# A change to a kernel

A Trainium2 kernel in raw Bass. Each change is traced through the code before it is run; then its result is given, and at the end why.

## The inputs

From the reference program:

~~~python
kernel_name = 'mk_decoder_postln_d4_seqx_r8_32d529'
~~~

The reference program's inputs, by name, type and shape:

~~~text
x: float32 [4, 256, 128]
ctx_1024: float32 [4, 256, 128]
mask_Bx1xSxS2_ik1: int32 [4, 1, 256, 256]
L0_attn_A_log: float32 [128, 16]
L0_attn_W_xdt: float32 [64, 128]
L0_attn_b_xdt: float32 [64]
L0_attn_W_dt: float32 [128, 64]
L0_attn_b_dt: float32 [128]
L0_attn_W_B: float32 [16, 128]
L0_attn_b_B: float32 [16]
L0_attn_W_C: float32 [16, 128]
L0_attn_b_C: float32 [16]
L0_attn_D: float32 [128]
L0_xattn_Wq: float32 [128, 128]
L0_xattn_bq: float32 [128]
L0_xattn_Wk: float32 [128, 128]
L0_xattn_bk: float32 [128]
L0_xattn_Wv: float32 [128, 128]
L0_xattn_bv: float32 [128]
L0_xattn_Wo: float32 [128, 128]
L0_xattn_bo: float32 [128]
L0_ffn_qw: float32 [128, 128]
L0_ffn_qb: float32 [128]
L0_ffn_kw: float32 [128, 32]
L0_ffn_kb: float32 [32]
L0_ffn_vw: float32 [128, 32]
L0_ffn_vb: float32 [32]
L0_ffn_ow: float32 [128, 128]
L0_ffn_ob: float32 [128]
L0_ffn_gate_w: float32 [128, 8]
L0_ffn_w1: float32 [8, 128, 256]
L0_ffn_w2: float32 [8, 256, 128]
L0_ffn_norm1_w: float32 [128]
L0_ffn_norm2_w: float32 [128]
L1_attn_weight: float32 [2048, 128]
L1_xattn_w_q: float32 [128, 128]
L1_xattn_w_k: float32 [128, 128]
L1_xattn_w_v: float32 [128, 128]
L1_xattn_w_o: float32 [128, 128]
L1_ffn_Wg: float32 [128, 8]
L1_ffn_bg: float32 [8]
L1_ffn_W1: float32 [8, 128, 256]
L1_ffn_b1: float32 [8, 256]
L1_ffn_W2: float32 [8, 256, 128]
L1_ffn_b2: float32 [8, 128]
L2_attn_w_qkv: float32 [128, 384]
L2_attn_b_qkv: float32 [384]
L2_attn_w_out: float32 [128, 128]
L2_attn_b_out: float32 [128]
L2_xattn_adj: float32 [256, 256]
L2_xattn_Wq: float32 [128, 128]
L2_xattn_bq: float32 [128]
L2_xattn_Wk: float32 [128, 128]
L2_xattn_bk: float32 [128]
L2_xattn_Wv: float32 [128, 128]
L2_xattn_bv: float32 [128]
L2_xattn_Wo: float32 [128, 128]
L2_xattn_bo: float32 [128]
L2_ffn_gate_w: float32 [8, 128]
L2_ffn_w1: float32 [8, 512, 128]
L2_ffn_w2: float32 [8, 128, 512]
L2_ffn_w3: float32 [8, 512, 128]
L3_attn_Wq: float32 [128, 1024]
L3_attn_Wk: float32 [128, 1024]
L3_attn_Wv: float32 [128, 1024]
L3_attn_Wo: float32 [1024, 128]
L3_attn_Kq: float32 [16, 64, 64]
L3_attn_Kk: float32 [16, 64, 64]
L3_xattn_Wq: float32 [128, 128]
L3_xattn_Wkv: float32 [16, 128]
L3_xattn_Wc: float32 [128, 128]
L3_ffn_Wr: float32 [128, 8]
L3_ffn_br: float32 [8]
L3_ffn_W1: float32 [8, 128, 256]
L3_ffn_b1: float32 [8, 256]
L3_ffn_W2: float32 [8, 256, 128]
L3_ffn_b2: float32 [8, 128]
~~~

## The kernel

This version passes the check below. Parts that the changes do not touch are left out, as marked.

~~~python
from collections import deque
from contextlib import ExitStack
import concourse.bass as bass
from concourse import mybir
B, S, D = 4, 256, 128
NH, DH = 16, 8
NT = B * S
TPB = S // 128
NTT = NT // 128
NE = 8
SCALE = float(DH) ** -0.5
NEG = -1e30
CAPACITY = int(1.25 * NT * 2 / NE)
LN_EPS = 1e-5
RMS_EPS = 1e-6
NSTATE, DT_RANK = 16, 64
NSCAN = 3
DISPATCHED = 2
BY_PE = 2
NBLOCK, NGROUP, PER_GROUP = 15, 5, 3
HD, FD = 64, 64
PART_ROWS = ((slice(0, 3), slice(3, 6, 2), slice(4, 5)), (slice(0, 1), slice(1, 6, 4), slice(2, 5)))
ROWS_K = 6 * DH
SHIFT_ROW = ROWS_K
ROWS_ALL = ROWS_K + 2
NPAIR = NH // 2
HALF = NPAIR // 2
NBUF_P = 8
NBUF_L = 8
NFEAT = 5
NEARLY = 7
NROWS = 3
SLOT_HEAD = [s // 2 + NPAIR * (s % 2) for s in range(NH)]
VALUE_HEAD = [SLOT_HEAD[8 * r + 4 * half + j] for half in range(2) for r in range(2) for j in range(4)]
OUT_HEAD = [SLOT_HEAD[8 * r + 4 * half + j] for r in range(2) for j in range(4) for half in range(2)]
CROSS = (0, 3, 5)
BIASED = {0: 0, 1: 1, 4: 2, 5: 3}
SELF_WIDE = 2
CAUSAL = 4
MASKED = 5
GATHERED = 6
SUBLAYERS = [("mamba", 0), ("attn", 0), ("attn", 1), ("moe", 0), ("attn", 2), ("attn", 3), ("moe", 1),
             ("attn", 4), ("attn", 5), ("moe", 2), ("linear", 0), ("attn", 6), ("moe", 3)]
SUB_OF = {x: s for s, x in enumerate(SUBLAYERS)}
LAST = len(SUBLAYERS) - 1
RMS_SUBLAYERS = (2, 3)
MOE_F = (256, 256, 512, 256)
PE, ACT, DVE, POOL, SP = range(5)
COST = {
# ... lines 50 to 70 left out
LANDING = {"SC": 2.2, "BL": 2.5, "YS": 2.2, "YG": 2.2, "RL": 2.1, "ROWS": 4.2, "SHIFT": 3.2, "GB": 2.2, "GL": 2.5, "LD": 2.5, "LW": 4.0}
KB_PER_US = 400.0
KB = {"RH": 256, "RL": 512, "ROWS": 768, "SHIFT": 8, "GB": 8, "GL": 256, "BL": 192, "YS": 192, "LW": 1024,
      ("LD", "w"): 2048, ("LD", "part"): 2048, ("LD", "wide"): 1024, ("LD", "mask"): 1536, ("LD", "mask2"): 512, ("LD", "mask3"): 512, ("LD", "lin"): 2048,
      ("LD", "select"): 576, ("LD", "ctx"): 128, ("LD", "zero"): 1920}
HOP = 0.2
NARROW = ("LB", "SM", "P2", "MT", "MB", "MC")
TO_NARROW, TO_WIDE = 0.09, 0.04
PIPE = 0.2
FILL, FILL_OVER, FILL_ONE = 0.9, 0.3, 0.22
LOOK_BACK, ENOUGH = 3.4, 0.85
TABLE = {"P2": "exp", "LF": "exp", "DZ": "exp", "MX": "exp", "DL": "exp"}
TABLE_LOAD = 1.4
# ... lines 84 to 105 left out
def table(st):
    if st[0] == "MH":
        return ("gelu", "gelu", None, None)[st[1]]
    if st[0] == "DH":
        return "silu"
    if st[:2] == ("GATE", 1):
        return "exp"
    return TABLE.get(st[0])
def finish_steps(s, b):
    steps = [("STAT", s, b)]
    if SUBLAYERS[s] == ("moe", 0):
        steps.append(("STAT2", s, b))
    steps.append(("NORM", s, b))
    if s != LAST:
        steps.append(("XT", s, b))
    return steps
def weighing(a, b, g):
    return ("PV" if g % 2 else "PA", a, b, g // 2)
def expert_units(m):
    return [(e, f) for e in range(NE) for f in range(MOE_F[m] // 256)]
UNITS = [(0, 0), (0, 1), (0, 2), (0, 3), (1, 0), (1, 1), (1, 2), (1, 3),
# ... lines 127 to 129 left out
def attention_behind(s):
    return SUBLAYERS[s + 1][1] if s < LAST and SUBLAYERS[s + 1][0] == "attn" and SUBLAYERS[s + 1][1] in BIASED else None
# ... lines 132 to 147 left out
        chain = []
# ... lines 149 to 188 left out
    def x_of(s, b):
        return [("XT", s - 1, b)] if s else []
    def at(n):
        return UNITS[n]
    def narrow_before(n):
        n -= 1
        while n >= 0 and at(n)[0] == SELF_WIDE:
            n -= 1
        return [at(n)] if n >= 0 else []
    def out_read(n):
        if n < 0:
            return []
        return [("STAT", SUB_OF[("attn", SELF_WIDE)], at(n)[1])] if at(n)[0] == SELF_WIDE else [("OT", *at(n))]
    def routed_before(m, b, back):
        order = [(m, b) for m in range(4) for b in range(B) if m != DISPATCHED]
        i = order.index((m, b)) - back
        return order[i] if i >= 0 else None
    def unit_before(m, b, u, back):
        units = expert_units(m)
        i = b * len(units) + units.index(u) - back
        return (m, i // len(units), *units[i % len(units)]) if i >= 0 else None
# ... lines 210 to 283 left out
        before = routed_before(m, b, 2)
# ... lines 285 to 287 left out
        before = routed_before(m, b, 1)
# ... lines 289 to 352 left out
        before = ([("SM", MASKED, b - 1, NPAIR - 1)] if way == 0 else [("P2", MASKED, b - 1, NPAIR - 1)]) if b else []
# ... lines 354 to 356 left out
        before = unit_before(m, b, (e, f), 8)
# ... lines 358 to 367 left out
        before = routed_before(m, b, 2)
# ... lines 369 to 430 left out
SYMBOLS = "abcdefghijklmnopqrstuvwxyzABCDEFGHIJKLMNOPQRSTUVW"
ORDER = (
# ... lines 433 to 455 left out
def kbytes(st):
    return KB.get(st[0], KB.get(st[:2], 0))
# ... lines 458 to 467 left out
        st = queues[j][heads[j]]
# ... lines 469 to 507 left out
PSUM_STEPS = ("SM", "P2", "PA", "ZV", "Z", "V", "QK", "MT", "OT", "OX", "Y", "XT", "GATE", "RANK", "GB", "DT", "DZ", "BC", "MY", "MB", "MC", "MN", "MH", "BI", "YT",
              "SLOT", "BT", "DH", "DG", "DX", "DO",
              "GQ", "GS", "GT", "GM", "LC", "LV", "LF", "LT", "LA", "LO", "LN", "LB", "LY", "FILL")
def stat_source(st):
    kind, a = SUBLAYERS[st[1]]
    return ({"mamba": "MY", "linear": "LY", "moe": "YT", "attn": "Y"}[kind],) + ((a,) if kind in ("moe", "attn") else ()) + (st[2],)
def released_by(st):
    if st[0] == "YC":
        return ("BI", *st[1:])
    if st[0] == "PV":
        return ("PA", *st[1:])
    if st[0] == "MY":
        return ("MN", st[1])
    if st[0] == "LR":
        return ("LN", *st[1:])
    if st[0] == "STAT" and SUBLAYERS[st[1]] not in (("attn", SELF_WIDE), ("moe", DISPATCHED)):
        return stat_source(st)
    return None
HELD_FOR = ("PA", "LN", "MN", "BI", "MY", "Y", "LY", "YT")
WIDE_STEPS = {"SM": 2, "P2": 2}
def banks_of(st):
    return WIDE_STEPS.get(st[0], 1)
def decoder(nc, I, scratch, gate_rows_out, lin_out, slots_in, slots_out, out):
    fp32, bf16, u32, i32 = mybir.dt.float32, mybir.dt.bfloat16, mybir.dt.uint32, mybir.dt.int32
    ALU, ACT, AX = mybir.AluOpType, mybir.ActivationFunctionType, mybir.AxisListType
# ... lines 533 to 535 left out
    for st in steps:
# ... lines 537 to 541 left out
        if st[0] in PSUM_STEPS:
# ... lines 543 to 545 left out
    with ExitStack() as ctx:
        def sb(name, shape, dt=fp32):
            return ctx.enter_context(nc.sbuf_tensor(name, shape, dt))
        def sem(name):
            return ctx.enter_context(nc.semaphore(name))
        bank = [ctx.enter_context(nc.psum_tensor(f"bank{i}", [128, 512], fp32)) for i in range(8)]
        def psum(st, j=0):
            return bank[place[st, j]]
        x_tok = sb("x_tok", [128, NTT, D])
        xT = sb("xT", [128, NT])
        ctxT = sb("ctxT", [128, NT])
        res = sb("res", [128, B, TPB, D])
# ... lines 558 to 566 left out
        QKR = sb("QKR", [128, NROWS, 2, NPAIR, S], bf16)
        V = sb("V", [128, 2, TPB, NH, 32])
# ... lines 569 to 571 left out
        P = sb("P", [128, NBUF_P, TPB * S])
# ... lines 573 to 577 left out
        ident = sb("ident", [128, 128])
        identb = sb("identb", [128, 128], bf16)
        not_yet = sb("not_yet", [128, S + 128])
        earlier = sb("earlier", [128, 128])
        ones = sb("ones", [128, 128])
        iota = sb("iota", [128, S])
        gate_w = sb("gate_w", [128, 4, NE])
# ... lines 585 to 601 left out
        rank = sb("rank", [128, TPB, NE])
        pick = sb("pick", [128, 32], bf16)
        gT = sb("gT", [NE, 2, S])
        memT = sb("memT", [128, S])
        ctx_tok = sb("ctx_tok", [128, TPB, D])
        def carve(kb, *shape):
            n = 1
            for k in shape:
                n *= k
            v = room[:, int(kb * 256):int(kb * 256) + n]
            if len(shape) > 1:
                names = " ".join(f"a{i}" for i in range(len(shape)))
                v = v.rearrange(f"p ({names}) -> p {names}", **{f"a{i}": k for i, k in enumerate(shape)})
            return v
# ... lines 616 to 641 left out
        ZW = D + 2
# ... lines 643 to 647 left out
        def features(i):
            if i >= NEARLY:
                return le[:, (i - NEARLY) % NFEAT]
            if i < 4:
                flat = P[:, 2 * i:2 * i + 2, :].rearrange("p n s -> p (n s)")
            else:
                flat = QKR[:, i - 4, 0].rearrange("p i s -> p (i s)").bitcast(fp32)
            return flat.rearrange("p (h a f) -> p h a f", a=2, f=FD)
        lv, select, one_of, den = carve(52, TPB, NH, HD), carve(60, 8, 128), carve(64, 5, 32), carve(65, S)
# ... lines 657 to 662 left out
        def weight(a, j):
            if a == SELF_WIDE and j < 2:
                return by_dim
            return wA[:, 4 * a + j - (0 if a < SELF_WIDE else 2 if (a, j) == (SELF_WIDE, 2) else 3), :]
        one_col = sb("one_col", [128, 1])
        clipped, masked = sem("clipped"), sem("masked")
        lmax_v = sb("lmax", [128, 8, 2])
        lden = sb("lden", [128, 2, NH])
        filled = {k: sem(f"{k}_filled") for k in PSUM_STEPS if k not in ("MN", "LN", "BI", "FILL", "GT", "GM")}
        read = {k: sem(f"{k}_read") for k in PSUM_STEPS if k not in ("FILL", "GT", "GM")}
        for x in (filled, read):
            x["GT"] = x["GM"] = x["GQ"]
        filled["MA"] = sem("MA_filled")
        filled["MO"], filled["LM"], filled["PV"] = sem("MO_filled"), sem("LM_filled"), sem("PV_filled")
        den_done, den_part, den_rest = sem("den_done"), sem("den_part"), sem("den_rest")
        lin_stored, lin_loaded = sem("lin_stored"), sem("lin_loaded")
        consts = sem("consts")
        rows_split = sem("rows_split")
        side_in = sem("side_in")
        loaded, mamba_in = sem("loaded"), sem("mamba_in")
        rows_stored_to = [sem("rows_stored_to0"), sem("rows_stored_to1")]
        rem_done, mid_done, split_done, rows_in = sem("rem_done"), sem("mid_done"), sem("split_done"), [sem(f"rows_in{i}") for i in range(NROWS)]
        shift_in = [[sem(f"shift_in{i}_{h}") for h in range(2)] for i in range(NROWS)]
        mask_more = [sem("mask2_in"), sem("mask3_in")]
        experts_in, EXPERTS_IN = sem("experts_in"), (32, 64, 112, 144)
        shift_done, bias_sum, bias_split = sem("shift_done"), sem("bias_sum"), sem("bias_split")
        first_max = sem("first_max")
        stat_done, rstd_done, norm_done, residual_done = sem("stat_done"), sem("rstd_done"), sem("norm_done"), sem("residual_done")
        dve_chain, act_chain, pool_chain = sem("dve_chain"), sem("act_chain"), sem("pool_chain")
        dz_act, dz_dve, abar_done, scan_done, gated_done, state_out = (
            sem("dz_act"), sem("dz_dve"), sem("abar_done"), sem("scan_done"), sem("gated_done"), sem("state_out"))
        top_done, gate_exp, gates_done, ranked = sem("top_done"), sem("gate_exp"), sem("gates_done"), sem("ranked")
        rows_stored, gb_in, scaled = [sem("rows_stored0"), sem("rows_stored1")], [sem(f"gb_in{k}") for k in range(4)], sem("scaled")
        slots_done = sem("slots_done")
        scattered, blocks_in, blocks_out = sem("scattered"), [sem(f"blocks_in{i}") for i in range(2)], [sem(f"blocks_out{i}") for i in range(2)]
        back_in = [sem(f"back_in{i}") for i in range(2)]
        lexp_done, lsum_done, lfeat_done, out_done = (
            sem("lexp_done"), sem("lsum_done"), sem("lfeat_done"), sem("out_done"))
        units = [st for st in steps if st[0] == "QK"]
        unit = {(st[1], st[2]): i for i, st in enumerate(units)}
        exps = [(st, p) for st in steps if st[0] == "P2" for p in range(2)]
        exp_no = {(*st[1:3], st[3] + NPAIR * p): i + 1 for i, (st, p) in enumerate(exps)}
        def weighs(n):
            (_, a, b, i), p = exps[n]
            return ("ZV", b, i + NPAIR * p) if a == SELF_WIDE else weighing(a, b, i // 2)
        def last_scores(n):
            return ("P2", units[n][1], units[n][2], NPAIR - 1)
        STATS = [st for st in steps if st[0] in ("STAT", "STAT2")]
# ... lines 711 to 714 left out
        def scaled_by(eng, m, b, e):
            eng.wait_ge(scaled, scale_no[("HG", m, b, e, 0)])
        def slot_of(b, e):
            return (b * NE + e) % 8
        def slot_free(eng, m, b, e):
            before = b * NE + e - 8
            if before >= 0:
                full(eng, ("MO", m, before // NE, before % NE, 0))
        def block_no(st):
            return NBLOCK * st[1] + st[2]
        def block_at(i):
            return i // NBLOCK, i % NBLOCK
        def group_no(st):
            return NGROUP * st[1] + st[2]
        def last_unit(m):
            return (NE - 1, MOE_F[m] // 256 - 1)
        def finished(eng, st):
            eng.wait_ge(read[st[0]], emptied.get(st, banks_of(st) * count[st]))
        def full(eng, st):
            eng.wait_ge(filled[st[0]], banks_of(st) * count[st])
        split_maxima = [st for st in steps if st[0] == "SM" and st[1] in (CAUSAL, MASKED)]
        def causal_before(st, p):
            return 2 * split_maxima.index(st) + p + 1
        def sides(n):
            return 1 if units[n][1] == SELF_WIDE else 2
        def sides_before(n):
            return sum(sides(i) for i in range(n))
        def head_no(st, p):
            return 2 * (count[st] - 1) + p + 1
        block = ctx.enter_context(nc.Block())
        N_MAMBA, N_LIN = 2, 3
        N_LOADED0 = 10
        @block.sync
        def _(sp):
            def load(dst, name, to):
                sp.dma_start(dst, I[name]).then_inc(to, 16)
            load(xT[:, :], "xT", mamba_in)
            load(small, "scan_w", mamba_in)
            load(ctxT[:, :], "ctxT", loaded)
            load(wA[:, :, :], "w_attn", loaded)
            load(by_dim, "by_dim", loaded)
            load(bqk[:, :, :], "b_qk", loaded)
            load(bvo[:, :, :, :], "b_vo", loaded)
            load(gate_w[:, :, :], "gate_w", loaded)
            load(gate_b[:, :, :], "gate_b", loaded)
            load(b1[:, :, :, :], "b1", loaded)
            load(b2[:, :, :], "b2", loaded)
            load(norm_w[:, :, :], "norm_w", loaded)
            for i in range(2):
                load(lraw_w[64 * i:64 * i + 64, :, :, :], f"lin_w{i}", lin_loaded)
            load(lraw_k, "lin_k", lin_loaded)
            load(w1s[0], "w1_0", experts_in)
            load(w2s[0], "w2_0", experts_in)
            def store(n, q, part):
                rows = scratch[n % 2, q, PART_ROWS[q][part]].rearrange("r p t -> p r t")
                sp.dma_start(rows, (parts[:, n % 2, 0, 2 - part, :] if q >= sides(n) else parts[:, n % 2, q, part, :]).unsqueeze(1).to_broadcast([128, rows.shape[1], S])).then_inc(rows_stored_to[n % 2], 16)
            def store_last(n):
                at = scratch[n % 2, 0, PART_ROWS[0][2].start]
                to_keys = 6 + PART_ROWS[1][0].start - PART_ROWS[0][2].start
                rows = bass.AP(at.tensor, at.offset, [[S, 128], [to_keys * 128 * S, 2], [1, S]])
                if sides(n) == 1:
                    x = parts[:, n % 2, 0, 2, :].unsqueeze(1).to_broadcast([128, 2, S])
                else:
                    x = parts[:, n % 2].rearrange("p q w t -> p (q w) t")[:, 2:4, :]
                sp.dma_start(rows, x).then_inc(rows_stored_to[n % 2], 16)
            for st in steps:
                if st[0] == "RH":
                    n = unit[st[1:]]
                    finished(sp, ("QK", *st[1:]))
                    if n >= 2:
                        sp.wait_ge(rows_in[(n - 2) % NROWS], 64 * ((n - 2) // NROWS + 1))
                    store(n, 0, 0)
                    store(n, 1, 2)
                elif st[0] == "RL":
                    n = unit[st[1:]]
                    sp.wait_ge(mid_done, sides_before(n + 1))
                    store(n, 0, 1)
                    store(n, 1, 1)
                    sp.wait_ge(split_done, sides_before(n + 1))
                    store_last(n)
                elif st[0] == "ROWS":
                    n = unit[st[1:]]
                    sp.wait_ge(rows_stored_to[n % 2], 80 * (n // 2 + 1))
                    if n >= NROWS:
                        full(sp, last_scores(n - NROWS))
                        if st[1] == GATHERED:
                            sp.wait_ge(filled["LT"], 2 * NEARLY)
                    else:
                        sp.wait_ge(consts, 2)
                    for q in range(2):
                        for p in range(2):
                            sp.dma_start(QKR[64 * p:64 * p + ROWS_K, n % NROWS, q, :, :],
                                         scratch[n % 2, q, :, 64 * p:64 * p + 64, :].rearrange("r (d h) t -> r d h t", d=DH)).then_inc(rows_in[n % NROWS], 16)
                elif st[0] == "SHIFT":
                    _, a, b, h = st
                    n = unit[(a, b)]
                    finished(sp, ("MT", a, b, h))
                    for p in range(2):
                        row = 64 * p + SHIFT_ROW
                        sp.dma_start(QKR[row:row + 2, n % NROWS, 0, HALF * h:HALF * (h + 1), :], msT[NPAIR * p:NPAIR * (p + 1), n % 2, h, :]).then_inc(shift_in[n % NROWS][h], 16)
                elif st[0] == "LW":
                    finished(sp, ("LC", 1, 1))
                    sp.dma_start(lin_out, lraw).then_inc(lin_stored, 16)
                elif st[0] == "GB":
                    _, m, b = st
                    finished(sp, st)
                    sp.dma_start(gate_rows_out[b], gT[:, b % 2, :]).then_inc(rows_stored[b % 2], 16)
                elif st == ("LD", "zero"):
# ... lines 823 to 850 left out
                elif st == ("LD", "wide"):
                    full(sp, ("MY", B - 1))
                    load(wide_w, "wide_w", side_in)
                elif st[:2] == ("LD", "w"):
                    m = st[2]
                    if m == 3:
                        full(sp, ("LA", B - 1, NH - 1))
                        sp.wait_ge(filled["LT"], count[("LT", 1, B - 1, TPB - 1, 1, 1)])
                        full(sp, ("LO", B - 1, 7))
                        load(w1s[m], f"w1_{m}", experts_in)
                    load(w2s[m], f"w2_{m}", experts_in)
                elif st[:2] == ("LD", "part"):
                    m = st[2]
                    if st[3]:
                        load(w3, "w3_2", experts_in)
                    else:
                        full(sp, ("MO", m - 1, B - 1, *last_unit(m - 1)))
                        if m == DISPATCHED:
                            full(sp, ("ZV", B - 1, NH - 1))
                            sp.wait_ge(norm_done, max(count[("NORM", SUB_OF[("moe", 0)], b)] for b in range(B)))
                        load(w1s[m], f"w1_{m}", experts_in)
                elif st == ("LD", "mask"):
                    full(sp, ("ZV", B - 1, NH - 1))
                    load(adj, "adj", side_in)
                    load(mask[:, 0], "mask0", side_in)
                    load(mask[:, 1], "mask1", side_in)
                elif st[0] == "LD" and st[1] in ("mask2", "mask3"):
                    b = int(st[1][4]) - 2
                    sp.wait_ge(bias_sum, max(count[("BIAS", b, way)] for way in range(2)))
                    load(mask[:, b], st[1], mask_more[b])
                elif st == ("LD", "lin"):
                    sp.wait_ge(read["P2"], 2 * count[("P2", MASKED, B - 1, NPAIR - 1)])
                    sp.wait_ge(lin_stored, 16)
                    sp.wait_ge(lin_loaded, 16 * N_LIN + 32)
                    load(lw[:, 2, :], "lin_v", lin_loaded)
                    load(lw[:, 3, :], "lin_o", lin_loaded)
                    sp.dma_start(lw[:, 0:2, :], lin_out).then_inc(lin_loaded, 16)
                elif st == ("LD", "select"):
                    full(sp, ("DO", 1, NBLOCK - 1))
                    load(select, "select", lin_loaded)
                    load(one_of, "one_of", lin_loaded)
                elif st[:2] == ("LD", "ctx"):
                    b = st[2]
                    if b:
                        full(sp, ("GM", b - 1))
                    sp.dma_start(ctx_tok[:, :, :], I["ctx"][:, TPB * b:TPB * (b + 1), :]).then_inc(side_in, 16)
                elif st[0] == "NORM" and st[1] == LAST:
                    b = st[2]
                    sp.wait_ge(norm_done, count[st])
                    sp.dma_start(out[b].rearrange("(t p) d -> p t d", p=128),
                                 x_tok[:, TPB * b:TPB * (b + 1), :]).then_inc(out_done, 16)
            sp.wait_ge(out_done, 16 * B)
        def wide_sum(b):
            return og[:, unit[(SELF_WIDE, b)] % 2, 0, :].rearrange("p (t d) -> p t d", d=D)
        @block.tensor
        def _(pe):
            def src(a, b):
                if a == GATHERED:
                    return memT[:, :]
                return (ctxT if a in CROSS else xT)[:, b * S:(b + 1) * S]
            def wait_x(s, b):
                if s:
                    finished(pe, ("XT", s - 1, b))
            pe.wait_ge(consts, 1)
            pe.wait_ge(mamba_in, 16 * N_MAMBA)
            for st in steps:
                k = st[0]
                if k in PSUM_STEPS:
                    for j in range(banks_of(st)):
                        if held[st, j] and held[st, j][0][0] != "FILL":
                            old, nth = held[st, j]
                            pe.wait_ge(read[old[0]], emptied.get(old, banks_of(old) * (count[old] - 1) + nth + 1))
                    bk = psum(st)
                last = None
                if k == "FILL":
                    for _ in range(st[2]):
                        nc.tensor.matmul(bk[:, :], identb[:, :], identb[:, :].unsqueeze(1).to_broadcast([128, 4, 128]), start=True, stop=True, skip_group_check=True)
                elif k == "DT":
                    last = nc.tensor.matmul(bk[0:DT_RANK, 0:S], wx_dt[:, :], xT[:, S * st[1]:S * (st[1] + 1)], start=True, stop=True)
                elif k == "DZ":
                    finished(pe, ("DT", st[1]))
                    last = nc.tensor.matmul(bk[:, 0:S], w_dt[0:DT_RANK, :], xdt[0:DT_RANK, S * st[1]:S * (st[1] + 1)], start=True, stop=True)
                elif k == "BC":
                    last = nc.tensor.matmul(bk[0:96, 0:S], wBC, xT[:, S * st[1]:S * (st[1] + 1)], start=True, stop=True)
                elif k in ("MB", "MC"):
                    _, n, b = st
                    pe.wait_ge(rows_split, b + 1)
                    row = n + NSTATE * int(k == "MC")
                    last = nc.tensor.matmul(bk[:, 0:S], pick[0:96, row:row + 1].to_broadcast([96, 128]), row_parts[:, S * b:S * (b + 1)], start=True, stop=True)
                elif k == "MA":
                    _, n, b = st
                    pe.wait_ge(gated_done, count[st])
                    last = nc.tensor.matmul(psum(("MN", b))[:, 0:S], ident[:, :], gc[:, (count[st] - 1) % NSCAN, :], start=(n == 0), stop=(n == NSTATE - 1), skip_group_check=True)
                elif k == "MY":
                    b = st[1]
                    pe.wait_ge(state_out, b + 1)
                    for t in range(TPB):
                        last = nc.tensor.transpose(bk[:, t * 128:(t + 1) * 128], yacc[:, b * S + t * 128:b * S + (t + 1) * 128], ident[:, :])
                elif k == "XT":
                    _, s, b = st
                    pe.wait_ge(norm_done, count[("NORM", s, b)])
                    for t in range(TPB):
                        last = nc.tensor.transpose(bk[:, t * 128:(t + 1) * 128], x_tok[:, TPB * b + t, :], ident[:, :])
                elif k == "GQ":
                    b = st[1]
                    wait_x(SUB_OF[("attn", GATHERED)], b)
                    last = nc.tensor.matmul(bk[:, 0:S], weight(SELF_WIDE, 2), xT[:, b * S:(b + 1) * S], start=True, stop=True)
                elif k == "GS":
                    _, b, t = st
# ... lines 960 to 973 left out
                elif k == "QK":
                    _, a, b = st
                    if unit[(a, b)] == 0:
                        pe.wait_ge(loaded, 16 * N_LOADED0)
                    wait_x(SUB_OF[("attn", a)], b)
                    if a == GATHERED:
                        finished(pe, ("GM", b))
                    for j, x in enumerate((xT[:, b * S:(b + 1) * S], src(a, b))[:sides(unit[(a, b)])]):
                        w = weight(a, j)
                        last = nc.tensor.matmul(bk[:, j * S:(j + 1) * S], w, x, start=True, stop=True)
# ... lines 984 to 991 left out
                elif k == "Z":
                    _, b, i = st
                    pe.wait_ge(side_in, 16)
                    wait_x(SUB_OF[("attn", SELF_WIDE)], b)
                    x = xT[:, b * S + (i // 4) * 128:b * S + (i // 4 + 1) * 128]
                    last = nc.tensor.matmul(bk[:, :], x, wide_w[:, 512 * (i % 4):512 * (i % 4 + 1)], start=True, stop=True)
                elif k == "SM":
                    _, a, b, i = st
                    n = unit[(a, b)]
                    buf = n % NROWS
                    if i == 0:
                        pe.wait_ge(rows_in[buf], 64 * (n // NROWS + 1))
                    for t in range(TPB):
                        nk = (t + 1) * 128 if a == CAUSAL else S
                        for p in range(2):
                            rows = slice(64 * p, 64 * p + ROWS_K)
                            last = nc.tensor.matmul(psum(st, p)[:, t * S:t * S + nk], QKR[rows, buf, 0, i, t * 128:(t + 1) * 128], QKR[rows, buf, 1, i, 0:nk],
                                                    start=True, stop=True, skip_group_check=True)
                            if t == TPB - 1 and p == 0:
                                last.then_inc(filled[k], 1)
                elif k == "MT":
# ... lines 1013 to 1015 left out
                    for t in range(TPB):
                        last = nc.tensor.matmul(bk[0:NH, t * 128:(t + 1) * 128], ms[:, n % 2, h, t, :], identb[:, :], start=True, stop=True)
                elif k == "P2":
                    _, a, b, i = st
                    n = unit[(a, b)]
                    buf = n % NROWS
                    if i % HALF == 0:
                        pe.wait_ge(shift_in[buf][i // HALF], 32 * (n // NROWS + 1))
                    if a == MASKED:
                        pe.wait_ge(bias_split, b + 1)
                        for p in range(BY_PE):
                            for w in range(3):
                                nc.tensor.matmul(psum(st, p)[:, :], identb[:, :], bias_parts[:, w, :], start=(w == 0), stop=False, skip_group_check=True)
                    for t in range(TPB):
                        q0 = t * 128 if a == CAUSAL else 0
                        for p in range(2):
                            rows = slice(64 * p, 64 * p + ROWS_ALL)
                            last = nc.tensor.matmul(psum(st, p)[:, t * S:t * S + S - q0], QKR[rows, buf, 1, i, t * 128:(t + 1) * 128], QKR[rows, buf, 0, i, q0:S],
                                                    start=not (a == MASKED and p < BY_PE), stop=True, skip_group_check=True)
                            if t == TPB - 1 and p == 0:
                                last.then_inc(filled[k], 1)
# ... lines 1037 to 1078 left out
                elif k == "GATE":
                    _, m, b = st
                    wait_x(SUB_OF[("moe", m)], b)
                    for t in range(TPB):
                        last = nc.tensor.matmul(bk[:, t * NE:(t + 1) * NE], xT[:, b * S + t * 128:b * S + (t + 1) * 128], gate_w[:, m, :], start=True, stop=True)
                elif k == "RANK":
                    _, m, b = st
                    pe.wait_ge(gates_done, count[("GATE", 0, b)])
                    flat = chosen[:, TPB * b:TPB * (b + 1), :].rearrange("p t e -> p (t e)")
                    nc.tensor.matmul(bk[:, 0:TPB * NE], earlier[:, :], flat, start=True, stop=True)
                    last = nc.tensor.matmul(bk[:, TPB * NE:2 * TPB * NE], ones[:, :], flat, start=True, stop=True)
                elif k == "GB":
                    _, m, b = st
# ... lines 1092 to 1219 left out
        def _(act):
            chain = [0]
            def link(ins):
                chain[0] += 1
                ins.then_inc(act_chain, 1)
                act.wait_ge(act_chain, chain[0])
            nc.scalar.preload_act_table_set("natural_log_exp_and_others")
            act.wait_ge(mamba_in, 16 * N_MAMBA)
            link(nc.scalar.activation(negA[:, :], negA[:, :], ACT.Exp))
            link(nc.scalar.mul(negA[:, :], negA[:, :], -1.0))
            for st in steps:
# ... lines 1231 to 1243 left out
                elif k == "DL":
                    c = slice(S * st[1], S * (st[1] + 1))
                    nc.scalar.activation(softp[:, c], softp[:, c], ACT.Ln, bias=one_col[:, 0:1]).then_inc(dz_act, 1)
                elif k == "MX":
                    _, n, b = st
# ... lines 1249 to 1260 left out
                elif k == "XT":
                    _, s, b = st
                    full(act, st)
                    nc.scalar.copy(xT[:, b * S:(b + 1) * S], bk[:, 0:S]).then_inc(read[k], 1)
                elif k == "GQ":
                    full(act, st)
# ... lines 1267 to 1285 left out
                elif k == "QK":
# ... lines 1287 to 1289 left out
                    if n == 0:
                        act.wait_ge(loaded, 16 * N_LOADED0)
                    if n >= 2:
                        act.wait_ge(split_done, sides_before(n - 1))
# ... lines 1294 to 1304 left out
                elif k == "Z":
# ... lines 1306 to 1309 left out
                    else:
                        act.wait_ge(consts, 3)
                    nc.scalar.copy(Z[:, b % 2, i // 4, 4 * (i % 4):4 * (i % 4) + 4, 0:D], bk[:, :].rearrange("p (h d) -> p h d", d=D)).then_inc(read[k], 1)
                elif k == "MT":
# ... lines 1314 to 1316 left out
                    if n >= 2:
                        act.wait_ge(shift_in[(n - 2) % NROWS][h], 32 * ((n - 2) // NROWS + 1))
                    nc.scalar.copy(msT[:, n % 2, h, :], bk[0:NH, 0:S]).then_inc(read[k], 1)
                elif k == "P2":
# ... lines 1321 to 1452 left out
                elif k == "LO":
                    _, b, g = st
                    full(act, st)
                    if b:
                        full(act, ("LY", b - 1))
                    else:
                        full(act, ("OT", MASKED, B - 1))
                    nc.scalar.copy(loT[:, g, :], bk[:, 0:S]).then_inc(read[k], 1)
        @block.gpsimd
        def _(pool):
            chain = [0]
            def link(ins):
                chain[0] += 1
                ins.then_inc(pool_chain, 1)
                pool.wait_ge(pool_chain, chain[0])
            for m in (ident, identb):
                link(nc.gpsimd.memset(m[:, :], 0.0))
                link(nc.gpsimd.affine_select(out=m[:, :], in_=m[:, :], compare_op=ALU.not_equal, fill=1.0, base=0, pattern=[[-1, 128]], channel_multiplier=1))
            nc.gpsimd.memset(ones[:, :], 1.0).then_inc(pool_chain, 1)
            nc.gpsimd.memset(one_col[:, :], 1.0).then_inc(pool_chain, 1)
            chain[0] += 2
            link(nc.gpsimd.memset(minus_half[:, :], -0.5))
            link(nc.gpsimd.memset(earlier[:, :], 1.0))
            link(nc.gpsimd.affine_select(out=earlier[:, :], in_=earlier[:, :], compare_op=ALU.is_ge, fill=0.0, base=-1, pattern=[[1, 128]], channel_multiplier=-1))
            link(nc.gpsimd.memset(not_yet[:, :], 0.0))
            diagonals = not_yet[:, :].rearrange("p (x s) -> p x s", s=128)[:, 0:3:2, :]
            link(nc.gpsimd.affine_select(out=diagonals, in_=diagonals, compare_op=ALU.is_ge, fill=NEG, base=0, pattern=[[0, 2], [-1, 128]], channel_multiplier=1))
            link(nc.gpsimd.iota(iota_i[:, :], pattern=[[1, S]], base=0, channel_multiplier=0))
            link(nc.gpsimd.tensor_tensor(pick[:, :], identb[:, 0:32], identb[:, 32:64], ALU.add))
            link(nc.gpsimd.tensor_tensor(pick[:, :], pick[:, :], identb[:, 64:96], ALU.add))
            nc.gpsimd.tensor_copy(iota[:, :], iota_i[:, :]).then_inc(consts, 1)
            nc.gpsimd.memset(QKR[:, :, 1], -1.0).then_inc(consts, 1)
            for st in steps:
                k = st[0]
                if k == "ME":
                    i = count[st]
                    finished(pool, ("MC", *st[1:]))
                    pool.wait_ge(scan_done, i)
                    if i > NSCAN:
                        pool.wait_ge(filled["MA"], i - NSCAN)
                    at = (i - 1) % NSCAN
                    nc.gpsimd.tensor_tensor(gc[:, at, :], hs[:, at, :], cs[:, at, :], ALU.mult).then_inc(gated_done, 1)
                elif k == "MS":
                    _, a, b, h = st
                    n = unit[(a, b)]
                    finished(pool, ("SM", a, b, HALF * h + HALF - 1))
                    if a in (CAUSAL, MASKED):
                        pool.wait_ge(first_max, causal_before(("SM", a, b, HALF * h + HALF - 1), 1))
                    if n >= 2:
                        full(pool, ("MT", units[n - 2][1], units[n - 2][2], h))
                    top_of = mx[:, n % 2].rearrange("p t (q i) -> p t q i", q=2)[:, :, :, HALF * h:HALF * (h + 1)]
                    hi, low = (ms[:, n % 2, h].rearrange("p t (q w i) -> p t q w i", q=2, w=2)[:, :, :, w, :] for w in range(2))
                    link(nc.gpsimd.tensor_copy(hi, top_of))
                    nc.gpsimd.tensor_tensor(low, top_of, hi, ALU.subtract).then_inc(shift_done, 1)
                elif k == "BP":
                    b = st[1]
                    pool.wait_ge(bias_sum, count[("BIAS", b, 1)])
                    if b:
                        full(pool, ("P2", MASKED, b - 1, NPAIR - 1))
                    else:
                        full(pool, ("MO", 1, B - 1, *last_unit(1)))
                    link(nc.gpsimd.tensor_copy(bias_parts[:, 0, :], biasf[:, 1, :]))
                    link(nc.gpsimd.tensor_tensor(bias_rest, biasf[:, 1, :], bias_parts[:, 0, :], ALU.subtract))
                    link(nc.gpsimd.tensor_copy(bias_parts[:, 1, :], bias_rest))
                    nc.gpsimd.tensor_tensor(bias_parts[:, 2, :], bias_rest, bias_parts[:, 1, :], ALU.subtract).then_inc(bias_split, 1)
                elif k == "LR":
                    b = st[1]
                    if b == 0:
                        pool.wait_ge(lin_loaded, 16 * N_LIN + 80 + 32)
                        link(nc.gpsimd.tensor_copy(chosen_rows, select))
                    for part in range(2):
                        pool.wait_ge(den_part, 2 * b + part + 1)
                        nc.gpsimd.tensor_tensor(den_parts if part else den[:, :], den[:, :], den_near, ALU.subtract).then_inc(den_rest, 1)
                elif k == "CM":
                    for p in range(2):
                        e = head_no(("P2", *st[1:]), p)
                        pool.wait_ge(read["P2"], e)
                        diagonals = P[:, (e - 1) % NBUF_P, 0:S + 128].rearrange("p (x s) -> p x s", s=128)[:, 0:3:2, :]
                        nc.gpsimd.affine_select(out=diagonals, in_=diagonals, compare_op=ALU.is_ge, fill=0.0, base=0,
                                                pattern=[[0, 2], [1, 128]], channel_multiplier=-1).then_inc(masked, 1)
                elif k == "SC":
                    _, pair, t = st
                    pool.wait_ge(lin_loaded, 16 * N_LIN + 32)
                    pool.wait_ge(slots_done, 2 * pair + 1)
                    if pair:
                        pool.wait_ge(scattered, 16 * 4 * TPB)
                    for w in range(2):
                        at = 8 * pair + 2 * t + w
                        nc.gpsimd.indirect_dma_start(slots_in[pair], bass.IndirectOffsetOnAxis(ap=slot_at[:, at:at + 1], axis=0),
                                                     x_tok[:, 2 * TPB * pair + t, :], None).then_inc(scattered, 16)
                elif k == "YG":
                    _, pair, t = st
                    for r in range(2):
                        pool.wait_ge(blocks_out[r], 16 * sum(i % 2 == r for i in range(NGROUP * (pair + 1))))
                    if pair:
                        pool.wait_ge(stat_done, stat_no[("STAT", SUB_OF[("moe", DISPATCHED)], t // TPB)])
                    else:
                        pool.wait_ge(split_done, sides_before(unit[(MASKED, B - 1)] + 1))
                    for w in range(2):
                        at = 8 * pair + 2 * t + w
                        nc.gpsimd.indirect_dma_start(back[:, t, w, :], None, slots_out[pair],
                                                     bass.IndirectOffsetOnAxis(ap=slot_at[:, at:at + 1], axis=0)).then_inc(back_in[t // TPB], 16)
                elif k == "XB":
                    _, s, b = st
                    if count[st] == 1:
                        pool.wait_ge(loaded, 16 * N_LOADED0)
                    full(pool, ("XT", s, b))
                    x, a = x_tok[:, TPB * b:TPB * (b + 1), :], attention_behind(s)
                    if a == 1:
                        link(nc.gpsimd.tensor_copy(x_before[:, TPB * b:TPB * (b + 1), :], x))
                    nc.gpsimd.tensor_tensor(x, x, bvo[:, BIASED[a], 1:2, :].to_broadcast([128, TPB, D]), ALU.add).then_inc(residual_done, 1)
                elif k in ("STAT", "STAT2"):
                    _, s, b = st
                    no = stat_no[st]
                    rms = k == "STAT" and SUBLAYERS[s] in (("attn", 1), ("moe", 0))
                    pool.wait_ge(stat_done, no)
                    link(nc.gpsimd.tensor_scalar(rstd[:, b, :], mv[:, b, :, 1], RMS_EPS if rms else LN_EPS, None, ALU.add))
                    nc.gpsimd.tensor_tensor(rstd[:, b, :], rstd[:, b, :], minus_half[:, :], ALU.pow).then_inc(rstd_done, 1)
                elif k == "SPLIT":
                    _, a, b = st
                    n = unit[(a, b)]
                    finished(pool, ("QK", a, b))
                    if n >= 2:
                        pool.wait_ge(rows_stored_to[n % 2], 80 * (n // 2))
                    for q in range(sides(n)):
                        x = qk32[:, n % 2, q, :]
                        nc.gpsimd.tensor_tensor(x, x, parts[:, n % 2, q, 2 * q, :], ALU.subtract).then_inc(rem_done, 1)
                    for q in range(sides(n)):
                        pool.wait_ge(mid_done, sides_before(n) + q + 1)
                        nc.gpsimd.tensor_tensor(parts[:, n % 2, q, 2 - 2 * q, :], qk32[:, n % 2, q, :], parts[:, n % 2, q, 1, :], ALU.subtract).then_inc(split_done, 1)
                elif st == ("Z", 0, 0):
                    full(pool, ("MY", B - 1))
                    nc.gpsimd.memset(Z[:, :, :, :, D:D + 1].rearrange("p b t h o -> p (b t h o)"), 1.0).then_inc(consts, 1)
                elif k == "LS":
                    i = count[st]
                    pool.wait_ge(lsum_done, i)
                    x = features(i - 1).rearrange("p h a f -> p (h a) f")
                    nc.gpsimd.tensor_tensor(x, x, lden[:, (i - 1) % 2].unsqueeze(2).to_broadcast([128, 16, FD]), ALU.mult).then_inc(lfeat_done, 1)
                elif k == "LA":
                    i = count[st]
                    finished(pool, st)
                    diagonals = P[:, (i - 1) % NBUF_L, 0:S + 128].rearrange("p (x s) -> p x s", s=128)[:, 0:3:2, :]
                    nc.gpsimd.affine_select(out=diagonals, in_=diagonals, compare_op=ALU.is_ge, fill=0.0, base=0,
                                            pattern=[[0, 2], [1, 128]], channel_multiplier=-1).then_inc(masked, 1)
        @block.vector
        def _(dve):
            chain = [0]
            def link(ins):
                chain[0] += 1
                ins.then_inc(dve_chain, 1)
                dve.wait_ge(dve_chain, chain[0])
            V_ = nc.vector
            link(V_.memset(V[:, :, :, :, :], 0.0))
            for half in range(2):
                link(V_.memset(V[:, :, :, 8 * half:8 * half + 8, 16 * half + DH:16 * half + DH + 1], 1.0))
            dve.wait_ge(mamba_in, 16 * N_MAMBA)
            def statistics(src, b, rms):
                for t in range(TPB):
                    V_.bn_stats(stats[:, t, :], src[:, t, :]).then_inc(dve_chain, 1)
                chain[0] += TPB
                dve.wait_ge(dve_chain, chain[0])
                for t in range(TPB):
                    last = V_.bn_aggr(mv[:, b, t, :], stats[:, t, :])
                    if rms or t < TPB - 1:
                        last.then_inc(dve_chain, 1)
                        chain[0] += 1
                if rms:
                    dve.wait_ge(dve_chain, chain[0])
                    for t in range(TPB):
                        last = V_.scalar_tensor_tensor(out=mv[:, b, t, 1:2], in0=mv[:, b, t, 0:1], scalar=mv[:, b, t, 0:1],
                                                       in1=mv[:, b, t, 1:2], op0=ALU.mult, op1=ALU.add)
                        if t < TPB - 1:
                            last.then_inc(dve_chain, 1)
                            chain[0] += 1
                last.then_inc(stat_done, 1)
            for st in steps:
                k = st[0]
                bk = psum(st) if k in PSUM_STEPS else None
                if k == "BC":
                    c = slice(S * st[1], S * (st[1] + 1))
                    full(dve, st)
# ... lines 1634 to 1640 left out
                elif k == "DL":
                    c = slice(S * st[1], S * (st[1] + 1))
                    dve.wait_ge(dz_act, st[1] + 1)
                    link(V_.scalar_tensor_tensor(out=dt[:, c], in0=zb[:, c], scalar=0.0, in1=softp[:, c], op0=ALU.max, op1=ALU.add))
                    V_.tensor_tensor(dtu[:, c], dt[:, c], xT[:, c], ALU.mult).then_inc(dz_dve, 1)
                    dve.wait_ge(dz_dve, st[1] + 1)
                elif k == "MB":
# ... lines 1648 to 1657 left out
                elif k == "MY":
                    b = st[1]
                    c = slice(b * S, (b + 1) * S)
                    dve.wait_ge(filled["MA"], NSTATE * (b + 1))
                    V_.scalar_tensor_tensor(out=yacc[:, c], in0=xT[:, c], scalar=vecs[:, 1:2], in1=psum(("MN", b))[:, 0:S], op0=ALU.mult, op1=ALU.add).then_inc(read["MN"], 1)
                    dve.wait_ge(read["MN"], b + 1)
                    V_.tensor_tensor(yacc[:, c], yacc[:, c], xT[:, c], ALU.add).then_inc(state_out, 1)
                elif k == "STAT":
                    _, s, b = st
# ... lines 1667 to 1699 left out
                elif k == "STAT2":
# ... lines 1701 to 1705 left out
                    link(V_.tensor_tensor(res[:, b], res[:, b], x_before[:, TPB * b:TPB * (b + 1), :], ALU.add))
                    statistics(res[:, b], b, False)
                elif k == "NORM":
                    _, s, b = st
# ... lines 1710 to 1944 left out
def kernel(**inputs):
# ... lines 1946 to 1952 left out
    def tokens(a):
        return a.reshape(NTT, 128, D).transpose(1, 0, 2)
    def all_heads(a, n):
        return np.repeat(a.reshape(a.shape[:-1] + (n, DH)), NH // n, axis=-2).reshape(a.shape[:-1] + (D,))
# ... lines 1957 to 1979 left out
    def by_dim(a):
        return np.swapaxes(a.reshape(a.shape[:-1] + (2, NPAIR, DH)), -1, -2).reshape(a.shape)
    def by_head(a, order):
        return a.reshape(a.shape[:-1] + (NH, DH))[..., order, :].reshape(a.shape)
# ... lines 1984 to 1986 left out
    def both_ways(a):
        pair = np.stack([a, np.swapaxes(a, -1, -2)], axis=-3)
        pair = pair.reshape(pair.shape[:-2] + (TPB, 128, S))
        return np.moveaxis(pair, -2, 0).reshape((128,) + pair.shape[:-3] + (TPB * S,))
# ... lines 1991 to 1996 left out
    def up(a):
        return a.transpose(1, 0, 2)
    def down(a):
        return a.reshape(NE, -1, 128, D).transpose(2, 0, 1, 3)
    def rows(a):
        return np.broadcast_to(a[None], (128,) + a.shape)
# ... lines 2003 to 2013 left out
    scan_w[:, 192:288] = np.tile(np.concatenate([w["L0_attn_W_B"].T, w["L0_attn_W_C"].T], axis=1), (1, 3))
    scan_w[:, 288:304] = w["L0_attn_A_log"]
    scan_w[:, 304], scan_w[:, 305], scan_w[0:DT_RANK, 306] = w["L0_attn_b_dt"], w["L0_attn_D"], w["L0_attn_b_xdt"]
    scan_w[0:96, 307] = np.tile(np.concatenate([w["L0_attn_b_B"], w["L0_attn_b_C"]]), 3)
# ... lines 2018 to 2041 left out
    ins = {k: nc.dram_tensor(f"in_{k}", a.shape, mybir.dt.from_np(a.dtype), kind="ExternalInput").ap() for k, a in arrays.items()}
    out = nc.dram_tensor("out", (B, S, D), mybir.dt.float32, kind="ExternalOutput").ap()
    scratch = nc.dram_tensor("split_rows", (2, 2, 6, 128, S), mybir.dt.bfloat16, kind="Internal").ap()
    gate_rows_out = nc.dram_tensor("gate_rows", (B, NE, S), mybir.dt.float32, kind="Internal").ap()
    lin_out = nc.dram_tensor("linear_weights", (128, 2, 1024), mybir.dt.float32, kind="Internal").ap()
    slots_in, slots_out = ([nc.dram_tensor(f"{name}{i}", (128 * NBLOCK, D), mybir.dt.float32, kind="Internal").ap() for i in range(2)] for name in ("slots_in", "slots_out"))
# ... lines 2048 to 2051 left out
~~~

## The check

Each version is built for the chip and then run in the instruction-level simulator with its race detector on. The run must end, and the outputs must be finite and agree with the reference within bounds. A version can fail by a data race, a semaphore race, a deadlock, NaN or inf, wrong values, a read of memory that it has not written, or a refusal by the build. The simulator fills memory that was never written with NaN and refuses most reads of bytes that still belong to an earlier tile. The race detector takes semaphore waits and drains, with what follows from them, as order. Queue order serves between TensorE's matmuls and transposes, except in the row-tile case below; on another engine it does not order a compute instruction's write after an earlier compute instruction's read, whatever the distance. It also counts as data races, when nothing orders them, two engines on one PSUM bank and 32-partition quadrant, reads included; two matmuls from different row tiles of one tiling mode into one bank and quadrant; and two Pool instructions in which different Q7 cores both read or both write the same 16 partitions, the cores being counted from each operand's start partition. A wait on an engine's compute instruction covers its earlier compute instructions. Most reads of SBUF or PSUM bytes last written under another tensor's name are refused, padding included.

## Change 1, to the kernel above

~~~diff
--- before.py
+++ after.py
@@ -679,7 +679,7 @@
         consts = sem("consts")
         rows_split = sem("rows_split")
         side_in = sem("side_in")
-        loaded, mamba_in = sem("loaded"), sem("mamba_in")
+        loaded, mamba_in, others_in, first_rows_set = sem("loaded"), sem("mamba_in"), sem("others_in"), sem("first_rows_set")
         rows_stored_to = [sem("rows_stored_to0"), sem("rows_stored_to1")]
         rem_done, mid_done, split_done, rows_in = sem("rem_done"), sem("mid_done"), sem("split_done"), [sem(f"rows_in{i}") for i in range(NROWS)]
         shift_in = [[sem(f"shift_in{i}_{h}") for h in range(2)] for i in range(NROWS)]
@@ -748,8 +748,9 @@
         def _(sp):
             def load(dst, name, to):
                 sp.dma_start(dst, I[name]).then_inc(to, 16)
-            load(xT[:, :], "xT", mamba_in)
+            sp.dma_start(xT[:, 0:S], I["xT"][:, 0:S]).then_inc(mamba_in, 16)
             load(small, "scan_w", mamba_in)
+            sp.dma_start(xT[:, S:], I["xT"][:, S:]).then_inc(others_in, 16)
             load(ctxT[:, :], "ctxT", loaded)
             load(wA[:, :, :], "w_attn", loaded)
             load(by_dim, "by_dim", loaded)
@@ -801,6 +802,7 @@
                             sp.wait_ge(filled["LT"], 2 * NEARLY)
                     else:
                         sp.wait_ge(consts, 2)
+                        sp.wait_ge(first_rows_set, 1)
                     for q in range(2):
                         for p in range(2):
                             sp.dma_start(QKR[64 * p:64 * p + ROWS_K, n % NROWS, q, :, :],
@@ -911,10 +913,13 @@
             def wait_x(s, b):
                 if s:
                     finished(pe, ("XT", s - 1, b))
-            pe.wait_ge(consts, 1)
             pe.wait_ge(mamba_in, 16 * N_MAMBA)
+            begun = False
             for st in steps:
                 k = st[0]
+                if not begun and k not in ("DT", "BC"):
+                    pe.wait_ge(consts, 1)
+                    begun = True
                 if k in PSUM_STEPS:
                     for j in range(banks_of(st)):
                         if held[st, j] and held[st, j][0][0] != "FILL":
@@ -926,11 +931,15 @@
                     for _ in range(st[2]):
                         nc.tensor.matmul(bk[:, :], identb[:, :], identb[:, :].unsqueeze(1).to_broadcast([128, 4, 128]), start=True, stop=True, skip_group_check=True)
                 elif k == "DT":
+                    if st[1]:
+                        pe.wait_ge(others_in, 16)
                     last = nc.tensor.matmul(bk[0:DT_RANK, 0:S], wx_dt[:, :], xT[:, S * st[1]:S * (st[1] + 1)], start=True, stop=True)
                 elif k == "DZ":
                     finished(pe, ("DT", st[1]))
                     last = nc.tensor.matmul(bk[:, 0:S], w_dt[0:DT_RANK, :], xdt[0:DT_RANK, S * st[1]:S * (st[1] + 1)], start=True, stop=True)
                 elif k == "BC":
+                    if st[1]:
+                        pe.wait_ge(others_in, 16)
                     last = nc.tensor.matmul(bk[0:96, 0:S], wBC, xT[:, S * st[1]:S * (st[1] + 1)], start=True, stop=True)
                 elif k in ("MB", "MC"):
                     _, n, b = st
@@ -1468,6 +1477,10 @@
             for m in (ident, identb):
                 link(nc.gpsimd.memset(m[:, :], 0.0))
                 link(nc.gpsimd.affine_select(out=m[:, :], in_=m[:, :], compare_op=ALU.not_equal, fill=1.0, base=0, pattern=[[-1, 128]], channel_multiplier=1))
+            link(nc.gpsimd.tensor_tensor(pick[:, :], identb[:, 0:32], identb[:, 32:64], ALU.add))
+            nc.gpsimd.tensor_tensor(pick[:, :], pick[:, :], identb[:, 64:96], ALU.add).then_inc(consts, 1)
+            pool.wait_ge(consts, 1)
+            link(nc.gpsimd.memset(QKR[:, 1:NROWS, 1], -1.0))
             nc.gpsimd.memset(ones[:, :], 1.0).then_inc(pool_chain, 1)
             nc.gpsimd.memset(one_col[:, :], 1.0).then_inc(pool_chain, 1)
             chain[0] += 2
@@ -1478,10 +1491,7 @@
             diagonals = not_yet[:, :].rearrange("p (x s) -> p x s", s=128)[:, 0:3:2, :]
             link(nc.gpsimd.affine_select(out=diagonals, in_=diagonals, compare_op=ALU.is_ge, fill=NEG, base=0, pattern=[[0, 2], [-1, 128]], channel_multiplier=1))
             link(nc.gpsimd.iota(iota_i[:, :], pattern=[[1, S]], base=0, channel_multiplier=0))
-            link(nc.gpsimd.tensor_tensor(pick[:, :], identb[:, 0:32], identb[:, 32:64], ALU.add))
-            link(nc.gpsimd.tensor_tensor(pick[:, :], pick[:, :], identb[:, 64:96], ALU.add))
             nc.gpsimd.tensor_copy(iota[:, :], iota_i[:, :]).then_inc(consts, 1)
-            nc.gpsimd.memset(QKR[:, :, 1], -1.0).then_inc(consts, 1)
             for st in steps:
                 k = st[0]
                 if k == "ME":
@@ -1605,6 +1615,7 @@
             link(V_.memset(V[:, :, :, :, :], 0.0))
             for half in range(2):
                 link(V_.memset(V[:, :, :, 8 * half:8 * half + 8, 16 * half + DH:16 * half + DH + 1], 1.0))
+            nc.vector.memset(QKR[:, 0, 1], -1.0).then_inc(first_rows_set, 1)
             dve.wait_ge(mamba_in, 16 * N_MAMBA)
             def statistics(src, b, rms):
                 for t in range(TPB):
~~~

### Trace

1. Hunks in order.
 - Semaphores: `others_in` and `first_rows_set` are added.
 - SP loads: `xT[:, 0:S]` goes on `mamba_in`, `scan_w` stays there, and `xT[:, S:]` goes on `others_in`.
 - SP `ROWS`: for n < 3, a wait `first_rows_set` >= 1 is added after `consts` >= 2.
 - PE: the wait `consts` >= 1 moves from the head to the first step that is neither `DT` nor `BC`.
 - PE `DT`, `BC`: `others_in` >= 16 for b > 0.
 - Pool, early: the `pick` adds move up after `identb`, and the second one increments `consts`. A linked memset of `QKR[:, 1:NROWS, 1]` follows, ahead of `ones` and `one_col`.
 - Pool, late: the old `pick` adds and the full QKR memset go; the iota copy still increments `consts`.
 - DVE: a memset of `QKR[:, 0, 1]` increments `first_rows_set`.

2. Input counts. `mamba_in` gets the first quarter of xT and `small`, 16 + 16 = 32, and all its waits are for `16 * N_MAMBA` = 32. `others_in` gets one DMA, 16. The columns S: hold 768 fp32 per partition and together with 0:256 cover all 1024. No wait uses a partial sum of two DMAs. Closed.

3. Does a reader of xT columns beyond 256 lack an order? PE `DT` with b = 1 waits `others_in` >= 16 before it reads columns 256:512, and b = 3 waits before 768:1024. DVE `DL` reads `xT[:, c]` after `dz_act` >= b + 1. The chain is DMA, PE wait, `DT`, `finished(pe, ("DT", b))`, `DZ`, ACT, `dz_act`. For b = 0 the columns come under `mamba_in`, which DVE waits for at its head. DVE `MY` reads xT only after `filled["MA"]` reaches 16(b + 1), far behind `DL`. The ACT write of xT in `XT` follows `MY` and the norm. Closed.

4. `consts` values. Before: iota copy = 1, QKR memset = 2, Z memset = 3. After: second `pick` add = 1, iota copy = 2, Z memset = 3. Pool waits `consts` >= 1 itself before it goes on. The iota copy and the Z memset are issued in this order on one engine, and a wait on an engine's compute instruction covers its earlier compute ones. The value 3 used by ACT at `Z` still means the Z memset. There is no ambiguous increment.

5. QKR. `ROWS` for n = 0, 1, 2 waits `consts` >= 2 and `first_rows_set` >= 1. The first covers the linked Pool memset of slots 1 and 2; the second is the DVE memset of slot 0. The two memsets name slots 1:3 and 0, all of the old `QKR[:, :, 1]`. The DMA writes rows 64p to 64p + 47. Rows 48 and 49 of each half keep -1.0 and are read by PE `P2` with `ROWS_ALL`. PE reaches them after `rows_in`, whose DMAs were issued after both waits. Constant -1.0 into bf16 SBUF is legal on DVE. Closed.

6. `pick`. The first add waits through `link` on the `identb` affine_select; the second waits for the first. PE `MB` and `MC` read `pick` after PE's `consts` >= 1, since `MB` is not in ("DT", "BC"). `FILL` and `DZ` also trigger the wait if they come first. `DT` and `BC` read `wx_dt`, `wBC` and xT. The printed `scan_w` columns 192:288 hold the B and C weights, which arrive under `mamba_in`; neither step names `ident` or `pick`. Closed.

7. What did the old `consts` = 1 cover? The iota copy came after linked instructions that followed `ones`, `one_col`, `minus_half`, `earlier`, `not_yet` and `pick`, so PE's head wait carried all of them to anyone who later waited on PE. The new value 1 is raised by the second `pick` add, which is issued before `memset(ones)` and `memset(one_col)`. Each reader of those needs another path.

8. `earlier` and `ones` on PE: the printed reader is `RANK`. Before it PE has run `MA`, which waits `gated_done`, raised by Pool's `ME` after the whole Pool prologue. `ident` is first used by PE at `MA` and was made before `pick`. `not_yet` and `iota` serve attention and routing, which come after mamba. `minus_half` is read by Pool itself, after a link. These close.

9. `one_col` is read by ACT in `DL`: `nc.scalar.activation(softp[:, c], softp[:, c], ACT.Ln, bias=one_col[:, 0:1]).then_inc(dz_act, 1)`. Is the Pool write `nc.gpsimd.memset(one_col[:, :], 1.0)` ordered before it for b = 0? The ACT head waits `mamba_in` and its own `act_chain`. The `DL` branch itself has no wait. Its data come from `DZ` on PE, which now carries only `consts` >= 1, the `pick` add. The Pool sequence after it is the wait, the linked memset of `QKR[:, 1:NROWS, 1]`, then `ones`, then `one_col`. Nothing in that chain reaches `one_col`.

10. Could another Pool signal reach ACT before the first `DL`? Pool's first step signal in mamba is `gated_done` from `ME`, which needs `scan_done`. The scan uses `dt` and `dtu`, which DVE makes in `DL` only after `dz_act` >= 1. So `ME` must follow this Ln. DVE's memset and `first_rows_set` say nothing about Pool. The Z memset waits for `MY`. `consts` >= 3 on ACT is at `Z`, far later. The ACT branches for `DT` and `DZ` are left out; a direct Pool wait there would be the only rescue. In the version before, PE's head wait made one unnecessary.

11. Size of the window: slots 1 and 2 of the memset are 2 x 8 x 256 = 4096 bf16 elements per partition, now ahead of `one_col`. At about one element per cycle at 1.2 GHz this is some 3.4 µs on Pool, while the first quarter of xT lands sooner than before. The access can be early in time too, but the detector judges order in any case. The Trainium skill's overview says that engines run independently and synchronize only through semaphores, so the pair has no order.

12. Other neighbours. `ones` and `one_col` increment `pool_chain` twice, and the next link accounts for both through `chain[0] += 2`. The DVE memset of QKR slot 0 needs no predecessor, since it is the first writer of those bytes. No new deadlock: SP waits for `first_rows_set` only in steps, while the DVE memset precedes every DVE wait on SP loads.

13. Weighing: the input split, the counts and QKR hold. The finding is the unordered pair Pool memset of `one_col` against ACT Ln in `DL` for b = 0, on every schedule, unless a left-out ACT line waits for Pool. Reading unwritten bytes would be a consequence in time, ranked behind the race. The forecast is a data race in SBUF.

Verdict before the run: it fails with a data race (chance of passing: 14 in 100).

### Result

The version failed with a data race.

~~~text
RaceCondition: Single-core race (core 0)
READ(one_col) without proper synchronization with prior op WRITE(one_col) which is Pool instruction #14, but this READ is only synchronized with Pool instructions through #11.
Prior Instruction I-15175 :  PL Memset out=[dt.float32@one_col_set:[[1, 128], [1, 1]]] mode=Const constant=1065353216  update:S[pool_chain]++1
Current Instruction I-11175 : ACT Activation wait:S[act_chain]>=3 out=[dt.float32@room_set+16384:[[23040, 128], [1, 256]]] in=[dt.float32@room_set+16384:[[23040, 128], [1, 256]], dt.float32@one_col_set:[[1, 128], [1, 1]], 1, 0] func=ActivationFunctionType.Ln  update:S[dz_act]++1
~~~

## Trying a fix

Step 9 found this fault: Pool #14 is `memset(one_col)`, #11 the second `pick` add that raises `consts` to 1, and the ACT `Ln` of `DL` inherits only that. Both constants must precede #11; moving them keeps the early `pick` and the later long memset.

~~~diff
--- before.py
+++ after.py
@@ -1478,11 +1478,11 @@
                 link(nc.gpsimd.memset(m[:, :], 0.0))
                 link(nc.gpsimd.affine_select(out=m[:, :], in_=m[:, :], compare_op=ALU.not_equal, fill=1.0, base=0, pattern=[[-1, 128]], channel_multiplier=1))
+            nc.gpsimd.memset(ones[:, :], 1.0).then_inc(pool_chain, 1)
+            nc.gpsimd.memset(one_col[:, :], 1.0).then_inc(pool_chain, 1)
+            chain[0] += 2
             link(nc.gpsimd.tensor_tensor(pick[:, :], identb[:, 0:32], identb[:, 32:64], ALU.add))
             nc.gpsimd.tensor_tensor(pick[:, :], pick[:, :], identb[:, 64:96], ALU.add).then_inc(consts, 1)
             pool.wait_ge(consts, 1)
             link(nc.gpsimd.memset(QKR[:, 1:NROWS, 1], -1.0))
-            nc.gpsimd.memset(ones[:, :], 1.0).then_inc(pool_chain, 1)
-            nc.gpsimd.memset(one_col[:, :], 1.0).then_inc(pool_chain, 1)
-            chain[0] += 2
             link(nc.gpsimd.memset(minus_half[:, :], -0.5))
             link(nc.gpsimd.memset(earlier[:, :], 1.0))
~~~

The first `pick` link now waits for both constant memsets, and `consts` >= 1 carries them through PE and `DZ` to the ACT `Ln`. The `pool_chain` total and the three `consts` values stay as they were, so no count should break. The remaining risk is a second hidden pair: a left-out reader, or a buffer sharing bytes with `iota_i`, may have relied on the old PE head wait. A pass is the likelier outcome. Chance of passing: 82 in 100.

The patched version passed the check.

The run confirms that the check passes; the patched version was not run on a chip. The patch cures the fault. "Both constants must precede #11" is false: as far as the printed readers show, only `one_col` must, and only if the ACT `Ln` is to keep taking its Pool order from `consts` >= 1, since step 8 gives `ones` an ordered path to `RANK`, its one printed reader. Moving `ones` too is more order than needed, and it puts one more memset ahead of the `pick` signal. That `DL` gets its Pool order through `DZ` rests partly on left-out ACT lines.

## Why change 1 failed

A wait for an increment on a compute instruction orders a reader after the compute writes that its engine issued up to that increment, not after that engine's later ones. Before the change, PE's head wait for `consts` >= 1 meant the iota copy, issued after `memset(one_col)`, and ACT took that order over from PE.

A chip would be exposed too: the overview skill page says that engines run in parallel and synchronize only through semaphores, so the bias could be read before it is written.

The trace in hindsight. The forecast before the run was right. Step 9 decided it, with step 7 asking what the old `consts` = 1 had covered. Step 12's "the DVE memset precedes every DVE wait on SP loads" holds in the printed lines, and step 11's 2 x 8 x 256 = 4096 elements recounts. Steps 9 and 10 rested on left-out ACT lines for `DT` and `DZ`; the failing run settles that no line there waits far enough on Pool. Step 8's closure for `earlier` agrees with the patched version, which still issues it after the first `consts` increment; its closure for `ones` is no longer tested there, since that memset moved ahead. The time window in step 11 remains an estimate, not measured.

To carry over. When a semaphore increment moves earlier in an engine's prologue, list every read and write issued after its new place that the old increment covered, and find for each conflicting access that relied on it, including those that wait only through a third engine, a different ordered path.
